# A change to a kernel

A Trainium2 kernel in raw Bass. Each change is traced through the code before it is run; then its result is given, and at the end why.

## The inputs

The reference program's inputs, by name, type and shape:

~~~text
x: float32 [32, 64, 128]
ctx_1024: float32 [32, 64, 128]
L0_xattn_Wq: float32 [128, 128]
L0_xattn_bq: float32 [128]
L0_xattn_Wk: float32 [128, 128]
L0_xattn_bk: float32 [128]
L0_xattn_Wv: float32 [128, 128]
L0_xattn_bv: float32 [128]
L0_xattn_Wo: float32 [128, 128]
L0_xattn_bo: float32 [128]
L0_ffn_w_gate: float32 [128, 8]
L0_ffn_w_g: float32 [8, 128, 176]
L0_ffn_w_u: float32 [8, 128, 176]
L0_ffn_w_d: float32 [8, 176, 128]
L1_xattn_Wq: float32 [128, 128]
L1_xattn_bq: float32 [128]
L1_xattn_Wk: float32 [128, 128]
L1_xattn_bk: float32 [128]
L1_xattn_Wv: float32 [128, 128]
L1_xattn_bv: float32 [128]
L1_xattn_Wo: float32 [128, 128]
L1_xattn_bo: float32 [128]
L1_ffn_gate_w: float32 [128, 8]
L1_ffn_W1: float32 [8, 128, 512]
L1_ffn_b1: float32 [8, 512]
L1_ffn_W2: float32 [8, 512, 128]
L1_ffn_b2: float32 [8, 128]
~~~

## The kernel

This version passes the check below. Parts that the changes do not touch are left out, as marked.

~~~python
import itertools
from contextlib import ExitStack
import numpy as np
import concourse.bass as bass
from concourse import mybir
F32 = mybir.dt.float32
F16 = mybir.dt.float16
BF16 = mybir.dt.bfloat16
U32 = mybir.dt.uint32
ALU = mybir.AluOpType
ACT = mybir.ActivationFunctionType
AX = mybir.AxisListType
P = 128
SEQ = 64
PER_TILE = P // SEQ
D = 128
HEADS = 16
HD = D // HEADS
PAIRS = HEADS // 2
QUADS = 4
QUAD = HEADS // QUADS
HALF = HEADS * SEQ // 2
VW = HD + 1
EXPERTS = 8
# ... lines 25 to 28 left out
STEPS1 = M1 // P
# ... lines 30 to 32 left out
G = 4
EPS = 1e-5
WSCALE = 1024.0
# ... lines 36 to 48 stand in the diff
        eng.wait_ge(sem, value)
def build(nc, a, out):
    tokens = a["x"].shape[0] * a["x"].shape[1]
    TILES = tokens // P
    GROUPS = TILES // G
    GT = G * P
    with ExitStack() as ctx:
        def sb(name, shape, dt):
            return ctx.enter_context(nc.sbuf_tensor(name, shape, dt))
        def sems(names, suffix=""):
            return {n: ctx.enter_context(nc.semaphore(n + suffix)) for n in names.split()}
        x = sb("x_res", [P, TILES, D], F32)
        mv = sb("mean_var", [P, TILES, 2], F32)
        rstd = sb("rstd", [P, TILES], F32)
# ... lines 63 to 69 stand in the diff
        ident = sb("ident", [P, P], F32)
        ident16 = sb("ident16", [P, P], F16)
        iota8 = sb("iota8", [P, EXPERTS], F32)
        expert_rows = sb("expert_rows", [P, HID0], F16)
        two_rows = sb("two_rows", [P, P], F16)
# ... lines 75 to 91 left out
        b2_rows = sb("b2_rows", [P, EXPERTS, D], F16)
        before16 = sb("before16", [P, P], F16)
# ... lines 94 to 106 stand in the diff
        keys = sb("keys", [P, 2, QUAD, tokens], F16)
        q_T = sb("q_T", [P, 2, tokens], F16)
# ... lines 109 to 113 left out
        rows32 = w0_words[:, 0:TILES * ROW].rearrange("p (t r) -> p t r", r=ROW)
        slots32 = w0_words[:, TILES * ROW:(TILES + 2 * LOADS) * ROW].rearrange("p (m h r) -> p m h r", m=LOADS, r=ROW)
        w12_flat = sb("w12", [P, 2 * 2 * EXPERTS * M1], F16)
        w12 = w12_flat[:, :].rearrange("p (i c n) -> p i c n", i=2, c=8)
        w1 = w12[:, :, 0:4, :].rearrange("p i c (e f) -> p i (c e) f", f=M1)
# ... lines 119 to 130 stand in the diff
        def carve(shape, dt):
            n = int(np.prod(shape)) * (4 if dt == F32 else 2) // 4
            ap = area[:, used[0]:used[0] + n]
            used[0] += n
            assert used[0] <= 13136, used
            if dt != F32:
                ap = ap.bitcast(dt)
            names = "abcd"[:len(shape)]
            if len(shape) > 1:
                ap = ap.rearrange(f"p ({' '.join(names)}) -> p {' '.join(names)}", **dict(zip(names[1:], shape[1:])))
            return ap
# ... lines 142 to 156 left out
        act_f = carve([4, GT], F32)
# ... lines 158 to 173 left out
        comb16 = carve([TILES, P], F16)
        comb_end = used[0]
        used[0] = comb_words
        pick = carve([TILES, 2, EXPERTS], F32)
        chosen16 = carve([TILES, EXPERTS], F16)
        ranked = carve([4, EXPERTS], F32)
        picked = carve([4, 2, EXPERTS], F32)
# ... lines 181 to 191 stand in the diff
        xT_now = fx[:, 0, 0:2 * P].rearrange("p (n k) -> p n k", n=2)
        xs_T = fx[:, 1, :].bitcast(F16).rearrange("p (m i k) -> p m i k", m=2, i=2)
        hid1 = area[:, 2048:6144].bitcast(F16).rearrange("p (n i k) -> p n i k", n=8, i=2)
        ys = [part[:, n, :, :] for part in (area[:, 6144:7168].rearrange("p (n h d) -> p n h d", n=4, h=2),
                                            fx[:, 2:4, :].rearrange("p g (m h d) -> p (g m) h d", m=2, h=2)) for n in range(4)]
        ps = ctx.enter_context(nc.psum_tensor("ps", [P, 8, 512], F32))
        half_bank = [ps[:, b, :].bitcast(F16) for b in range(8)]
        m_bank = ps[:, 7, 2 * P:2 * P + P // 2].bitcast(BF16)
        PARTS = ((0, 4), (4, 8), (8, 12), (12, 15), (15, 16))
        part_bank = (0, 1, 2, 3, 5)
        POOL_ROWS = 12
        s = sems("ld_x0 ld_x1 ld_x2 ld_x3 ld_c0 ld_c1 ld_c2 ld_c3 ld_w0 ld_w1 ld_k ld_s col_ps cols ids ones wt_ps wt_hi wt_lo ct_ps ct_hi ct_lo "
                 "small_hi small_lo zero st agg ag rs out_d ch0_in ch_in0 ch_in1 ch_hi ch_lo init bv bo_ps bo b2")
# ... lines 205 to 211 stand in the diff
        SUM = [F[1][f"sum{n}"] for n in range(GROUPS)]
        sorted_rows = nc.dram_tensor("sorted_rows", (EXPERTS * SLOTS + ST, ROW), U32).ap()
        expert_sums = nc.dram_tensor("expert_sums", (2 * SLOTS + MT * ST, D), F32).ap()
# ... lines 215 to 222 left out
        PIECES = len(PIECE_STEPS)
        x_dram = a["x"].rearrange("b s d -> (b s) d").rearrange("(t p) d -> p t d", p=P)
# ... lines 225 to 230 stand in the diff
            return next((p for p, (t0, t1) in enumerate(SORT_PARTS) if t == t1 + 2), None)
        def part_ranked(t):
# ... lines 233 to 235 left out
        def value_parts(j, h2):
            rows = slice(64 * h2, 64 * h2 + 64)
            f = ps[rows, 4 + j % 2, :].rearrange("p (s a h v) -> p s a h v", s=4, h=2, v=HD)[:, :, :, h2, :]
            hi, lo = (vals[rows, c, 2 * j:2 * j + 2, :, :, h2, 0:HD].rearrange("p t b a v -> p (t b) a v") for c in range(2))
# ... lines 240 to 242 left out
        def _(sp):
# ... lines 244 to 253 left out
            def place_keys(l, part):
# ... lines 255 to 259 left out
                for n in range(QUADS):
                    for j in range(QUAD):
                        rows = slice(32 * n + HD * j, 32 * n + HD * j + HD)
# ... lines 263 to 279 left out
            def load_chunk(c):
                sp.dma_start(w_stage[:, c % 2, :].rearrange("p (a b) -> p a b", b=chunks[c].shape[2]),
# ... lines 282 to 285 left out
            sp.wait_ge(s["init"], 16 * 5)
            for n in range(FILLS):
# ... lines 288 to 294 stand in the diff
            for c in range(2, len(chunks)):
                sp.wait_ge(s["ch_lo"], PIECES + 2 * (c - 1))
                load_chunk(c)
            place_keys(1, 0)
            place_keys(1, 1)
# ... lines 300 to 317 stand in the diff
            for g in range(GROUPS):
                for h in range(2):
                    t0 = G * g + 2 * h
                    sp.wait_ge(q["add"], (G + 2) * g + G + h + 1)
                    sp.dma_start(out_dram[:, t0:t0 + 2, :], x[:, t0:t0 + 2, :]).then_inc(s["out_d"], 16)
            sp.wait_ge(s["out_d"], 16 * 2 * GROUPS)
        @block.scalar
        def _(act):
# ... lines 326 to 334 left out
            def keys_high(l, g):
                n = GROUPS * l + g
                act.wait_ge(KV["k_ps"], n + 1)
                nc.scalar.activation(k_T[:, 0, g * GT:(g + 1) * GT], ps[:, 2 + g % 2, :], ACT.Identity,
                                     bias=bias16[:, 3 * l + 1:3 * l + 2]).then_inc(KV["k_hi"], 1)
            def values_high(l, j):
                act.wait_ge(KV["v_ps"], 2 * GROUPS * l + j + 1)
                for h2 in range(2):
                    hi, lo, f = value_parts(j, h2)
# ... lines 344 to 349 left out
            def queries_high(l, g):
                n = GROUPS * l + g
                act.wait_ge(KV["q_ps"], n + 1)
                nc.scalar.activation(q_T[:, 0, g * GT:(g + 1) * GT], ps[:, 7, :], ACT.Identity,
                                     bias=bias16[:, 3 * l:3 * l + 1]).then_inc(KV["q_hi"], 1)
# ... lines 355 to 358 left out
            def attention(l):
                q = A
                def step(t):
# ... lines 362 to 412 left out
            def routing_high(q, p):
                t0, t1 = PARTS[p]
# ... lines 415 to 435 left out
            def experts0():
                q = F[0]
                for n in range(N0 + 1):
# ... lines 439 to 442 left out
                    if n >= 1:
                        act.wait_ge(q["gt"], n)
                        positive_wait(act, q["down"], n - 4)
                        nc.scalar.activation(hid[:, (n - 1) % 4, 0, :], gated[:, (n - 1) % 4, :], ACT.Copy).then_inc(q["hi"], 1)
                    if n % K0 in CHUNK_STEPS:
                        c = 4 * (n // K0) + CHUNK_STEPS.index(n % K0)
                        act.wait_ge((s["ch_in0"], s["ch_in1"])[c % 2], 16 * (c // 2 + 1))
                        nc.scalar.activation(w12[:, 0, c, :], w_stage[:, c % 2, :], ACT.Copy, scale=WSCALE).then_inc(s["ch_hi"], 1)
            def experts1():
                q = F[1]
# ... lines 453 to 485 stand in the diff
                act.wait_ge(q["pr"], 4)
                for g in range(GROUPS):
                    act.wait_ge(SUM[g], 32)
                    for t in range(G * g, G * g + G):
                        nc.scalar.activation(sums[:, 1, t, :], sums[:, 1, t, :], ACT.Copy, scale=prob[:, t, 1:2]).then_inc(q["wq"], 1)
# ... lines 491 to 530 left out
        def _(pool):
# ... lines 532 to 553 left out
            def attention(l):
                q = A
                def step(t):
# ... lines 557 to 568 left out
                    if alive(t + 3):
# ... lines 570 to 576 left out
                        nc.gpsimd.tensor_tensor(m_lo, m4, m_hi, ALU.subtract).then_inc(q["ml"], 1)
                    if alive(t + 1):
                        pool.wait_ge(q["p_f"], T + 2)
                        pool.wait_ge(q["p_hi"], 2 * T + 4)
# ... lines 581 to 587 stand in the diff
                    step(t)
            def scatter(t):
                q = F[1]
                if t == 0:
                    pool.wait_ge(q["tok"], 1)
                pool.wait_ge(q["place"], next(p for p, (t0, t1) in enumerate(SORT_PARTS) if t0 <= t < t1) + 1)
# ... lines 594 to 600 stand in the diff
                nc.gpsimd.tensor_scalar(b2_hi[32:33, :, :], b2_raw[32:33, :, :], WSCALE, None, ALU.mult).then_inc(s["b2"], 1)
                pool.wait_ge(s["b2"], 33)
                nc.gpsimd.tensor_scalar(b2_raw[32:33, :, :], b2_raw[32:33, :, :], WSCALE, None, ALU.mult).then_inc(s["b2"], 1)
                pool.wait_ge(s["b2"], 34)
                nc.gpsimd.tensor_tensor(b2_rows[32:33, :, :], b2_raw[32:33, :, :], b2_hi[32:33, :, :], ALU.subtract).then_inc(s["b2"], 1)
# ... lines 606 to 626 left out
                row_normalise(1, t)
            pool.wait_ge(s["init"], 16 * (5 + FILLS + 1))
# ... lines 629 to 640 stand in the diff
        def _(dve):
            def spread(t, slot):
# ... lines 643 to 713 left out
            def attention(l):
# ... lines 715 to 733 left out
                def step(t):
# ... lines 735 to 777 left out
                    if alive(t + 3):
# ... lines 779 to 781 left out
                        for h in range(2):
                            nc.vector.tensor_reduce(mx[:, v, h * hh:(h + 1) * hh], ps[:, 2 * v + h, :].rearrange("p (h k) -> p h k", k=SEQ),
                                                    axis=AX.X, op=ALU.max).then_inc(q["mx"], 1)
                    if alive(t - 1):
                        dve.wait_ge(q["y_ps"], T)
                        nc.vector.scalar_tensor_tensor(x[:, t - 1, :], ps[:, 7, P:2 * P], inv, x[:, t - 1, :], ALU.mult, ALU.add).then_inc(q["res"], 1)
# ... lines 788 to 800 left out
            rank_steps = itertools.count(1)
            def sort_step(t):
                i = part_chosen(t)
                if i is not None:
                    choose(i)
# ... lines 806 to 811 stand in the diff
                r, n = slice(t0, t1), t1 - t0
                c = 320 + EXPERTS * (t0 % 4)
                dve.wait_ge(q["lg_ps"], t1)
                nc.vector.tensor_copy(logits[:, r, :], ps[:, 7, c:c + n * EXPERTS].rearrange("p (t e) -> p t e", e=EXPERTS)).then_inc(q["lg"], 1)
                dve.wait_ge(q["lg"], i + 1)
                for t in range(t0, t1):
# ... lines 818 to 822 left out
                nc.vector.tensor_copy(rows32[:, r, D:D + 2], top_i[:, r, 0:2]).then_inc(q["rk"], 1)
# ... lines 824 to 827 left out
                nc.vector.tensor_tensor(chosen16[:, r, :], pick[:, r, 0, :], pick[:, r, 1, :], ALU.add).then_inc(q["a16"], 1)
            def locate(i):
                q = F[1]
                t0, t1 = SORT_PARTS[i]
# ... lines 832 to 836 left out
                nc.vector.tensor_tensor(bases[:, (i + 1) % 2, :], ps[:, 7, 384:392], base, ALU.add).then_inc(q["bs"], 1)
                dve.wait_ge(q["rk"], next(rank_steps))
                nc.vector.tensor_tensor(picked[:, 0:n, :, :], pick[:, r, :, :], ranked[:, 0:n, :].unsqueeze(2).broadcast_to([P, n, 2, EXPERTS]),
                                        ALU.mult).then_inc(q["rk"], 1)
                dve.wait_ge(q["rk"], next(rank_steps))
                with nc.allow_low_precision(reason="row numbers, whole and below 2 ** 15"):
                    nc.vector.tensor_reduce(place[:, r, :], picked[:, 0:n, :, :], axis=AX.X, op=ALU.add).then_inc(q["place"], 1)
                dve.wait_ge(q["place"], i + 1)
                dve.wait_ge(q["bs"], i + 1)
            def sort_rows():
# ... lines 847 to 890 stand in the diff
                nc.vector.scalar_tensor_tensor(w_out[c][:, 1, r], w_stage0[c][:, r], WSCALE, w_out[c][:, 0, r],
                                               ALU.mult, ALU.subtract).then_inc(s["ch_lo"], 1)
# ... lines 893 to 921 left out
                nc.vector.tensor_tensor(comb, one_hot[:, 0, :, :], one_hot[:, 1, :, :], ALU.add).then_inc(q["cb"], 1)
                dve.wait_ge(q["cb"], 1)
                for col in (HI_ROW, HI2_ROW):
                    nc.vector.tensor_copy(comb16[:, :, col:col + EXPERTS], comb).then_inc(q["c16"], 1)
# ... lines 926 to 929 left out
                nc.vector.tensor_copy(combT[:, 0:tokens // 2], half_bank[6]).then_inc(q["ct_d"], 1)
# ... lines 931 to 934 left out
            def rank(q, p):
                t0, t1 = PARTS[p]
# ... lines 937 to 945 left out
            def low(q, p):
                t0, t1 = PARTS[p]
# ... lines 948 to 959 left out
                    nc.vector.tensor_tensor(gated[:, n % 4, :], ps[:, 4 + n % 2, :], act_f[:, n % 4, :], ALU.mult).then_inc(q["gt"], 1)
# ... lines 961 to 982 left out
                for t in range(G):
                    mean_var(t)
# ... lines 985 to 1012 stand in the diff
                    for t in range(G * g, G * g + G):
                        nc.vector.scalar_tensor_tensor(x[:, t, :], sums[:, 0, t, :], prob[:, t, 0:1], x[:, t, :], ALU.mult, ALU.add).then_inc(q["add"], 1)
                    for h in range(2):
                        t0 = G * g + 2 * h
                        dve.wait_ge(q["add"], (G + 2) * g + G + h)
                        dve.wait_ge(q["wq"], t0 + 2)
                        nc.vector.tensor_tensor(x[:, t0:t0 + 2, :], x[:, t0:t0 + 2, :], sums[:, 1, t0:t0 + 2, :], ALU.add).then_inc(q["add"], 1)
# ... lines 1020 to 1060 left out
        def _(pe):
            def three(dst, lhs, rhs, start=True, stop=True, **kw):
                pe.matmul(dst, lhs[0], rhs[0], start=start, stop=False, **kw)
                pe.matmul(dst, lhs[0], rhs[1], start=False, stop=False, **kw)
                return pe.matmul(dst, lhs[1], rhs[0], start=False, stop=stop, **kw)
# ... lines 1066 to 1277 left out
            def routing(l):
# ... lines 1279 to 1288 left out
                for t in range(TILES):
                    c = (t % 8) * P
                    mm = pe.transpose(half_bank[6 + t // 8][:, c:c + P], comb16[:, t, :], ident16[:, :])
                    if t % 8 == 7:
                        mm.then_inc(q["ct_ps"], 1)
            def down(dst, h, w, first, last):
                for t in range(G):
                    r = slice(t * P, (t + 1) * P)
                    mm = three(dst[:, r], (h[:, 0, r], h[:, 1, r]), w, start=first and t == 0, stop=last, skip_group_check=True)
# ... lines 1298 to 1309 left out
            def experts0():
                q = F[0]
                pe.wait_ge(q["ct_d"], 1)
                for n in range(N0 + LAG0):
# ... lines 1314 to 1323 left out
                    if n >= LAG0:
                        j = n - LAG0
                        pe.wait_ge(q["lo"], j + 1)
                        g, f = divmod(j, STEPS0)
                        if f == 0 and g >= 2:
                            pe.wait_ge(q["res"], g)
                        down(ps[:, 6 + g % 2, :], hid[:, j % 4, :, :],
                             (wd[:, 0, f * P:(f + 1) * P], wd[:, 1, f * P:(f + 1) * P]), f == 0, f == STEPS0 - 1).then_inc(q["down"], 1)
# ... lines 1332 to 1385 stand in the diff
            transpose_weights(0)
            pe.wait_ge(s["ld_k"], 16 * 6)
# ... lines 1388 to 1418 left out
def constants():
    rows = np.zeros((P, HID0), np.float16)
    for r in (HI_ROW, LO_ROW):
        rows[r + np.arange(HID0) // M0, np.arange(HID0)] = 1
    two = np.zeros((P, P), np.float16)
    two[[0, 32]] = 1
# ... lines 1425 to 1437 stand in the diff
    earlier = (lane < np.arange(P)[None, :]).astype(np.float16)
    p, c = np.arange(P)[:, None], np.arange(HALF)[None, :]
    minus = -((p % 32 < 2 * QUAD) & (p // 32 % 2 == c // (HALF // 2)) & (p % QUAD == c // SEQ % QUAD)).astype(np.float16)
    return {"minus_ones": minus, "table": table, "filler": fill.reshape(P, 4 * ROW), "before16": earlier, "ident": np.eye(P, dtype=np.float32), "expert_rows": rows, "two_rows": two,
            "iota8": np.broadcast_to(np.arange(EXPERTS, dtype=np.float32), (P, EXPERTS)).copy()}
# ... lines 1443 to 1455 left out
~~~

## The check

Each version is built for the chip and then run in the instruction-level simulator with its race detector on. The run must end, and the outputs must be finite and agree with the reference within bounds. A version can fail by a data race, a semaphore race, a deadlock, NaN or inf, wrong values, a read of memory that it has not written, or a refusal by the build. The simulator fills memory that was never written with NaN and refuses most reads of bytes that still belong to an earlier tile. The race detector takes semaphore waits and drains, with what follows from them, as order. Queue order serves between TensorE's matmuls and transposes, except in the row-tile case below; on another engine it does not order a compute instruction's write after an earlier compute instruction's read, whatever the distance. It also counts as data races, when nothing orders them, two engines on one PSUM bank and 32-partition quadrant, reads included; two matmuls from different row tiles of one tiling mode into one bank and quadrant; and two Pool instructions in which different Q7 cores both read or both write the same 16 partitions, the cores being counted from each operand's start partition. A wait on an engine's compute instruction covers its earlier compute instructions. Most reads of SBUF or PSUM bytes last written under another tensor's name are refused, padding included.

## Change 1, to the kernel above

~~~diff
--- before.py
+++ after.py
@@ -36,13 +36,20 @@
 ASCALE = 16.0
 ROW = D + 4
 SLOTS = 2048
-ST = 256
-MT = 23
+ST = 128
+PAIR = 2 * ST
+EARLY = 10
+MT0 = 12
+MT1 = 28
+MT = MT0 + MT1
+NP0 = MT0 // 2
+NP = MT // 2
+LAST = NP - 1
 LOADS = 4
 OUTS = 8
 FILLS = 16
-SORT_PARTS = ((0, 4), (4, 8), (8, 10), (10, 12), (12, 14), (14, 15), (15, 16))
-TABLE = 192
+SORT_PARTS = ((0, 4), (4, 8), (8, EARLY), (EARLY, 12), (12, 14), (14, 15), (15, 16))
+TABLE = 202
 HI_ROW, LO_ROW, HI2_ROW = 0, 32, 64
 def positive_wait(eng, sem, value):
     if not isinstance(value, int) or value > 0:
@@ -63,7 +70,6 @@
         mv_now = sb("mv_now", [P, 2 * G, 2], F32)
         act_warm = sb("act_warm", [P, 2], F32)
         zero_eps = sb("zero_eps", [P, 2], F32)
-        b1_now = sb("b1_now", [P, STEPS1, MT], F32)
         minus_half = sb("minus_half", [P, 1], F32)
         stats = sb("stats", [P, 2 * G, 6], F32)
         wait_carrier = sb("wait_carrier", [P, 2], F32)
@@ -94,13 +100,13 @@
         every16 = sb("every16", [P, P], F16)
         table = sb("table", [P, TABLE], F32)
         token_id = table[:, 0:16]
-        multiples = table[:, 16:24]
-        lane = table[:, 24:25]
-        tile_id = table[:, 25:25 + MT]
-        spare_row = table[:, 48:48 + 2 * MT].rearrange("p (j h) -> p j h", h=2)
-        tile_first = table[:, 168:168 + MT]
-        upto = table[:, 96:160].rearrange("p (a b) -> p a b", b=EXPERTS)
-        first_row = table[:, 160:168]
+        multiples = table[:, 16:32]
+        lane = table[:, 32:33]
+        tile_id = table[:, 33:33 + MT1]
+        tile_first = table[:, 61:61 + MT1]
+        spare_row = table[:, 89:89 + MT].rearrange("p (j h) -> p j h", h=2)
+        upto = table[:, 129:193].rearrange("p (a b) -> p a b", b=EXPERTS)
+        first_row = table[:, 193:201]
         filler_rows = sb("filler_rows", [P, 4 * ROW], F32)
         shift = sb("shift", [P, TILES], F32)
         ctx_T = sb("ctx_T", [P, 2, tokens], F16)
@@ -119,12 +125,13 @@
         w2 = w12[:, :, 4:8, :].rearrange("p i c (e j d) -> p i (c e) j d", j=STEPS1, d=D)
         w_stage = sb("w_stage", [P, 2, 2 * M1], F32)
         b1_rows = w_stage[0:EXPERTS, 0, 0:M1]
+        b1_now = w_stage[:, 1, 0:STEPS1 * MT].rearrange("p (f j) -> p f j", f=STEPS1)
         b2_raw = q_T[0:33, :, :].rearrange("p i n -> p (i n)").bitcast(F32)[:, 0:EXPERTS * D].rearrange("p (e d) -> p e d", e=EXPERTS)
         b2_hi = q_T[0:33, 1, 0:EXPERTS * D].rearrange("p (e d) -> p e d", e=EXPERTS)
         sums = keys[:, :, :, :].rearrange("p i j k -> p (i j k)").bitcast(F32)[:, 0:2 * TILES * D].rearrange("p (c t d) -> p c t d", c=2, d=D)
         filler = filler_rows[:, :].bitcast(U32).unsqueeze(1).broadcast_to([P, 2, 4 * ROW])
-        passed = expert_rows[:, 0:2 * MT * EXPERTS].bitcast(F32).rearrange("p (t e) -> p t e", e=EXPERTS)
-        weighed = expert_rows[:, 2 * MT * EXPERTS:4 * MT * EXPERTS].bitcast(F32).rearrange("p (t e) -> p t e", e=EXPERTS)
+        passed = expert_rows[:, 0:2 * MT1 * EXPERTS].bitcast(F32).rearrange("p (t e) -> p t e", e=EXPERTS)
+        weighed = expert_rows[:, 2 * MT1 * EXPERTS:4 * MT1 * EXPERTS].bitcast(F32).rearrange("p (t e) -> p t e", e=EXPERTS)
         w_stage0 = [w12_flat[:, :].bitcast(F32)[:, n * HID0:(n + 1) * HID0] for n in range(3)]
         area = sb("area", [P, 13136], F32)
         used = [0]
@@ -181,11 +188,15 @@
         place = carve([TILES, 2], F32).bitcast(U32)
         bases = carve([2, EXPERTS], F32)
         counts, tiles_of, ends = (carve([EXPERTS], F32) for n in range(3))
-        spans = carve([EXPERTS, 8], F32)
+        spans = carve([EXPERTS, 16], F32)
+        spans8 = carve([EXPERTS, EXPERTS], F32)
+        done = carve([EXPERTS + 1], F32)
+        done_step, left, begin = (carve([EXPERTS], F32) for n in range(3))
+        first_done = carve([1], F32)
         tile_e, tile_n, tile_row = (carve([MT], F32) for n in range(3))
         expert_i, row_i = (carve([MT], F32).bitcast(U32) for n in range(2))
         own_e = carve([MT], F32)
-        to_row = carve([MT, 2], F32).bitcast(U32)
+        to_row = carve([NP, 2], F32).bitcast(U32)
         own, to_now = (carve([2, 2], F32) for n in range(2))
         assert used[0] <= comb_end
         used[0] = comb_end
@@ -205,7 +216,7 @@
         KV = sems("k_ps k_hi k_lo v_ps v_hi v_lo kd0 kd1 xh xt_ps xt q_ps q_hi q_lo", "_kv")
         A = sems("s_half s_ps mx mh ml mt_ps mt fold ex p_ps p_hi p_f p_lo p_lop o_ps rd on ot_ps ot y_ps res", "_a")
         F = [sems("xh xt_ps xt_hi lg_ps lg top idx ex pr up act hi lo down "
-                  + ("xd xt_lo oh cb c16 ct_ps ct_a ct_d res t1 gt", "a16 rk_ps rk bs place tbl b1_ps b1 slots_ps xs_hi xs_lo gate y "
+                  + ("xd xt_lo oh cb c16 ct_ps ct_a ct_d res t1 gt", "sa a16 rk_ps rk bs place tbl b1_ps b1 slots_ps xs_hi xs_lo gate y "
                      "tok nm wq sc ld0 ld1 ld2 ld3 so0 so1 so2 so3 so4 so5 so6 so7 sum0 sum1 sum2 sum3 add")[l], f"_f{l}") for l in range(2)]
         LD = [F[1][f"ld{n}"] for n in range(LOADS)]
         SO = [F[1][f"so{n}"] for n in range(OUTS)]
@@ -225,6 +236,14 @@
         c_dram = a["ctx_1024"].rearrange("b s d -> (b s) d").rearrange("(t p) d -> p t d", p=P)
         out_dram = out.rearrange("b s d -> (b s) d").rearrange("(t p) d -> p t d", p=P)
         W_NAMES = [f"L{l}_xattn_W{n}" for l in range(2) for n in "qkvo"]
+        def halves(j):
+            return range(1) if j == LAST else range(2)
+        def width(j):
+            return ST * len(halves(j))
+        def rows_loaded(j):
+            return 16 * sum(len(halves(i)) for i in range(j % LOADS, j + 1, LOADS))
+        def rows_stored(n, before=NP):
+            return 16 * sum(len(halves(i)) for i in range(n, before, OUTS))
         def alive(t):
             return not isinstance(t, int) or 0 <= t < TILES
         def part_chosen(t):
@@ -288,7 +307,7 @@
                 r = slice(EXPERTS * SLOTS // FILLS * n, EXPERTS * SLOTS // FILLS * (n + 1))
                 sp.dma_start(sorted_rows[r, :].rearrange("(p m r) w -> p m (r w)", p=P, m=2), filler).then_inc(s["init"], 16)
             sp.dma_start(sorted_rows[EXPERTS * SLOTS:EXPERTS * SLOTS + ST, :].rearrange("(p r) w -> p (r w)", p=P),
-                         filler_rows[:, 0:2 * ROW].bitcast(U32)).then_inc(s["init"], 16)
+                         filler_rows[:, 0:ROW].bitcast(U32)).then_inc(s["init"], 16)
             sp.wait_ge(A["s_ps"], TILES)
             for r in (0, 32):
                 sp.dma_start(b2_raw[r:r + 1, :, :], a["L1_ffn_b2"].rearrange("(o e) d -> o e d", o=1)).then_inc(s["b2"], 16)
@@ -300,18 +319,23 @@
             sp.wait_ge(s["ch_lo"], PIECES + 2 * len(chunks))
             sp.dma_start(b1_rows, a["L1_ffn_b1"]).then_inc(s["b2"], 16)
             q = F[1]
+            def first_row_of(j, h):
+                return sp.value_load(row_i[0:1, 2 * j + h:2 * j + h + 1], min_val=0, max_val=EXPERTS * SLOTS)
             sp.wait_ge(q["tbl"], 2)
-            rows = [sp.value_load(row_i[0:1, j:j + 1], min_val=0, max_val=EXPERTS * SLOTS) for j in range(LOADS)]
-            sp.wait_ge(q["sc"], 2 * 16 * TILES)
-            for j in range(MT):
+            rows = [[first_row_of(j, h) for h in halves(j)] for j in range(LOADS)]
+            sp.wait_ge(q["sa"], 2 * 16 * EARLY)
+            for j in range(NP):
+                if j == NP0:
+                    sp.wait_ge(q["tbl"], 5)
+                    sp.wait_ge(q["sc"], 2 * 16 * (TILES - EARLY))
                 if j >= LOADS:
                     sp.wait_ge(q["slots_ps"], j - LOADS + 1)
                     sp.wait_ge(q["gate"], j - LOADS + 1)
-                    rows.append(sp.value_load(row_i[0:1, j:j + 1], min_val=0, max_val=EXPERTS * SLOTS))
-                row = rows[j]
-                sp.dma_start(slots32[:, j % LOADS, :, :].bitcast(U32), sorted_rows[bass.ds(row, ST), :].rearrange("(p h) w -> p h w", h=2)).then_inc(LD[j % LOADS], 16)
+                    rows.append([first_row_of(j, h) for h in halves(j)])
+                for h in halves(j):
+                    sp.dma_start(slots32[:, j % LOADS, h, :].bitcast(U32), sorted_rows[bass.ds(rows[j][h], ST), :]).then_inc(LD[j % LOADS], 16)
             for n in range(OUTS):
-                sp.wait_ge(SO[n], 32 * len(range(n, MT, OUTS)))
+                sp.wait_ge(SO[n], rows_stored(n))
             for g in range(GROUPS):
                 sp.dma_start(sums[:, 0, G * g:G * (g + 1), :],
                              expert_sums[0:SLOTS, :].rearrange("(p t) d -> p t d", p=P)[:, G * g:G * (g + 1), :]).then_inc(SUM[g], 16)
@@ -453,33 +477,45 @@
                 def slots_high(j):
                     act.wait_ge(q["slots_ps"], j + 1)
                     positive_wait(act, q["up"], 2 * j - 2)
-                    nc.scalar.activation(xs_T[:, j % 2, 0, :], ps[:, 4 + j % 2, 0:ST], ACT.Copy).then_inc(q["xs_hi"], 1)
+                    nc.scalar.activation(xs_T[:, j % 2, 0, 0:width(j)], ps[:, 4 + j % 2, 0:width(j)], ACT.Copy).then_inc(q["xs_hi"], 1)
                 def weigh(j):
                     act.wait_ge(q["down"], j + 1)
-                    positive_wait(act, SO[j % OUTS], 32 * (j // OUTS))
-                    nc.scalar.activation(ys[j % OUTS], ps[:, 6 + j % 2, 0:ST].rearrange("p (h d) -> p h d", h=2), ACT.Copy,
+                    positive_wait(act, SO[j % OUTS], rows_stored(j % OUTS, j))
+                    n = len(halves(j))
+                    nc.scalar.activation(ys[j % OUTS][:, 0:n, :], ps[:, 6 + j % 2, 0:width(j)].rearrange("p (h d) -> p h d", h=n), ACT.Copy,
                                          scale=1 / WSCALE).then_inc(q["y"], 1)
-                act.wait_ge(q["b1_ps"], 1)
-                nc.scalar.activation(b1_now[:, :, :], ps[:, 3, 0:STEPS1 * MT].rearrange("p (f j) -> p f j", f=STEPS1), ACT.Copy).then_inc(q["b1"], 1)
+                def first_biases(part):
+                    t0, t1 = ((0, MT0), (MT0, MT))[part]
+                    act.wait_ge(q["b1_ps"], part + 1)
+                    nc.scalar.activation(b1_now[:, :, t0:t1], ps[:, (3, 6)[part], PAIR:PAIR + STEPS1 * (t1 - t0)].rearrange("p (f j) -> p f j", f=STEPS1),
+                                         ACT.Copy).then_inc(q["b1"], 1)
+                first_biases(0)
                 slots_high(0)
                 slots_high(1)
                 act.wait_ge(q["b1"], 1)
-                for j in range(MT):
+                for j in range(NP):
+                    if j == NP0:
+                        act.wait_ge(q["b1"], 2)
                     for u in range(2):
                         n = 2 * j + u
                         act.wait_ge(q["up"], n + 1)
                         positive_wait(act, q["lo"], n - 3)
                         for f in range(2):
-                            nc.scalar.activation(act_f[:, n % 4, f * ST:(f + 1) * ST], ps[:, n % 4, f * ST:(f + 1) * ST], ACT.Gelu,
-                                                 bias=b1_now[:, 2 * u + f, j:j + 1], scale=1 / WSCALE).then_inc(q["act"], 1)
-                    if j + 2 < MT:
+                            for h in halves(j):
+                                r = slice(f * PAIR + h * ST, f * PAIR + h * ST + ST)
+                                mm = nc.scalar.activation(act_f[:, n % 4, r], ps[:, n % 4, r], ACT.Gelu,
+                                                          bias=b1_now[:, 2 * u + f, 2 * j + h:2 * j + h + 1], scale=1 / WSCALE)
+                        mm.then_inc(q["act"], 1)
+                    if j + 2 < NP:
                         slots_high(j + 2)
+                    if j == NP0 - 2:
+                        first_biases(1)
                     if j >= 2:
                         weigh(j - 2)
-                weigh(MT - 2)
-                weigh(MT - 1)
+                weigh(NP - 2)
+                weigh(NP - 1)
                 for n in range(OUTS):
-                    act.wait_ge(SO[n], 32 * len(range(n, MT, OUTS)))
+                    act.wait_ge(SO[n], rows_stored(n))
                 for g in range(GROUPS):
                     act.dma_start(sums[:, 1, G * g:G * (g + 1), :],
                                   expert_sums[SLOTS:2 * SLOTS, :].rearrange("(p t) d -> p t d", p=P)[:, G * g:G * (g + 1), :]).then_inc(SUM[g], 16)
@@ -581,7 +617,7 @@
                         positive_wait(pool, q["o_ps"], T)
                         nc.gpsimd.tensor_tensor(pT[:, (t + 1) % 2, 1, 4:8, :].rearrange("p a b -> p (a b)"), p_f[:, (t + 1) % 2, :],
                                                 pT[:, (t + 1) % 2, 0, 4:8, :].rearrange("p a b -> p (a b)"), ALU.subtract).then_inc(q["p_lop"], 1)
-                    if l == 1 and TILES // 2 <= t < TILES:
+                    if l == 1 and TILES // 2 <= t <= TILES:
                         scatter(t - TILES // 2)
                 pool.wait_ge(KV["q_ps"], GROUPS * (l + 1))
                 for t in range(-3, TILES + 2):
@@ -594,7 +630,7 @@
                 pool.wait_ge(q["xh"], t + 1)
                 for c in range(2):
                     nc.gpsimd.indirect_dma_start(out=sorted_rows, out_offset=bass.IndirectOffsetOnAxis(ap=place[:, t, c:c + 1], axis=0),
-                                                 in_=rows32[:, t, :].bitcast(U32), in_offset=None).then_inc(q["sc"], 16)
+                                                 in_=rows32[:, t, :].bitcast(U32), in_offset=None).then_inc(q["sa"] if t < EARLY else q["sc"], 16)
             def output_bias_rows():
                 pool.wait_ge(s["b2"], 32)
                 nc.gpsimd.tensor_scalar(b2_rows[0:1, :, :], b2_raw[0:1, :, :], WSCALE, None, ALU.mult)
@@ -629,12 +665,12 @@
             nc.gpsimd.tensor_copy(rows32[:, :, D + 2], token_id).then_inc(F[1]["tok"], 1)
             attention(1)
             q = F[1]
-            for t in range(TILES // 2, TILES):
+            for t in range(TILES // 2 + 1, TILES):
                 scatter(t)
-            for j in range(MT):
+            for j in range(NP):
                 pool.wait_ge(q["gate"], j + 1)
                 pool.wait_ge(q["y"], j + 1)
-                for h in range(2):
+                for h in halves(j):
                     nc.gpsimd.indirect_dma_start(out=expert_sums, out_offset=bass.IndirectOffsetOnAxis(ap=to_row[:, j, h:h + 1], axis=0),
                                                  in_=ys[j % OUTS][:, h, :], in_offset=None).then_inc(SO[j % OUTS], 16)
         @block.vector
@@ -806,6 +842,12 @@
                 i = part_ranked(t)
                 if i is not None:
                     locate(i)
+                if t == EARLY + 3:
+                    early_counts()
+                if t == EARLY + 4:
+                    early_tiles()
+                if t == EARLY + 5:
+                    early_rows()
             def choose(i):
                 q = F[1]
                 t0, t1 = SORT_PARTS[i]
@@ -847,44 +889,87 @@
                 q = F[1]
                 for t in range(TILES + 1, TILES + 4):
                     sort_step(t)
-                tile_table(q)
                 dve.wait_ge(q["top"], TILES)
                 nc.vector.tensor_tensor(diff, top_v[:, :, 1], top_v[:, :, 0], ALU.subtract).then_inc(q["pr"], 1)
+            def shares():
+                q = F[1]
                 dve.wait_ge(q["ex"], 1)
                 nc.vector.tensor_scalar(diff, prob[:, :, 1], 1.0, None, ALU.add).then_inc(q["pr"], 1)
                 dve.wait_ge(q["pr"], 2)
                 nc.vector.reciprocal(prob[:, :, 0], diff).then_inc(q["pr"], 1)
                 dve.wait_ge(q["pr"], 3)
                 nc.vector.tensor_tensor(prob[:, :, 1], prob[:, :, 1], prob[:, :, 0], ALU.mult).then_inc(q["pr"], 1)
-            def tile_table(q):
-                over_e = lambda ap: ap.unsqueeze(1).broadcast_to([P, MT, EXPERTS])
-                over_t = lambda ap: ap.unsqueeze(2).broadcast_to([P, MT, EXPERTS])
+            over_e = lambda ap, n: ap.unsqueeze(1).broadcast_to([P, n, EXPERTS])
+            over_t = lambda ap, n: ap.unsqueeze(2).broadcast_to([P, n, EXPERTS])
+            def whole_tiles(into):
+                q = F[1]
+                nc.vector.tensor_tensor(spans, counts.unsqueeze(2).broadcast_to([P, EXPERTS, 16]),
+                                        multiples.unsqueeze(1).broadcast_to([P, EXPERTS, 16]), ALU.is_gt).then_inc(q["rk"], 1)
+                dve.wait_ge(q["rk"], next(rank_steps))
+                nc.vector.tensor_reduce(into, spans, axis=AX.X, op=ALU.add).then_inc(q["rk"], 1)
+                dve.wait_ge(q["rk"], next(rank_steps))
+            def last_tiles(number):
+                q = F[1]
+                nc.vector.tensor_tensor(spans8, upto, number.unsqueeze(1).broadcast_to([P, EXPERTS, EXPERTS]), ALU.mult).then_inc(q["rk"], 1)
+                dve.wait_ge(q["rk"], next(rank_steps))
+                nc.vector.tensor_reduce(ends, spans8, axis=AX.X, op=ALU.add).then_inc(q["rk"], 1)
+                dve.wait_ge(q["rk"], next(rank_steps))
+            def tile_experts(t0, n):
+                q = F[1]
+                nc.vector.tensor_tensor(passed[:, 0:n, :], over_t(tile_id[:, 0:n], n), over_e(ends, n), ALU.is_ge).then_inc(q["rk"], 1)
+                dve.wait_ge(q["rk"], next(rank_steps))
+                nc.vector.tensor_reduce(tile_e[:, t0:t0 + n], passed[:, 0:n, :], axis=AX.X, op=ALU.add).then_inc(q["rk"], 1)
+                dve.wait_ge(q["rk"], next(rank_steps))
+                nc.vector.tensor_scalar(expert_i[:, t0:t0 + n], tile_e[:, t0:t0 + n], EXPERTS - 1.0, None, ALU.min).then_inc(q["tbl"], 1)
+            def tile_rows(t0, n, step):
+                q = F[1]
+                nc.vector.tensor_tensor(weighed[:, 0:n, :], passed[:, 0:n, :], over_e(step, n), ALU.mult).then_inc(q["rk"], 1)
+                dve.wait_ge(q["rk"], next(rank_steps))
+                nc.vector.tensor_reduce(tile_n[:, 0:n], weighed[:, 0:n, :], axis=AX.X, op=ALU.add).then_inc(q["rk"], 1)
+                dve.wait_ge(q["rk"], next(rank_steps))
+                nc.vector.scalar_tensor_tensor(tile_n[:, 0:n], tile_n[:, 0:n], -float(ST), tile_first[:, 0:n], ALU.mult, ALU.add).then_inc(q["rk"], 1)
+                dve.wait_ge(q["rk"], next(rank_steps))
+                nc.vector.scalar_tensor_tensor(tile_row[:, 0:n], tile_e[:, t0:t0 + n], float(SLOTS), tile_n[:, 0:n], ALU.mult, ALU.add).then_inc(q["rk"], 1)
+                dve.wait_ge(q["rk"], next(rank_steps))
+                nc.vector.tensor_scalar(row_i[:, t0:t0 + n], tile_row[:, 0:n], first_done if t0 else 0.0, float(EXPERTS * SLOTS),
+                                        ALU.add, ALU.min).then_inc(q["tbl"], 1)
+                nc.vector.tensor_scalar(own_e[:, t0:t0 + n], tile_e[:, t0:t0 + n], EXPERTS - 1.0, lane, ALU.min, ALU.is_equal).then_inc(q["tbl"], 1)
+            def early_counts():
+                q = F[1]
+                nc.vector.scalar_tensor_tensor(counts, bases[:, 1, :], 1.0 - ST, first_row, ALU.add, ALU.subtract).then_inc(q["rk"], 1)
+                dve.wait_ge(q["rk"], next(rank_steps))
+                nc.vector.memset(done[:, EXPERTS:EXPERTS + 1], 0.0).then_inc(q["rk"], 1)
+                dve.wait_ge(q["rk"], next(rank_steps))
+                whole_tiles(tiles_of)
+            def early_tiles():
+                q = F[1]
+                last_tiles(tiles_of)
+                nc.vector.tensor_tensor(begin, ends, tiles_of, ALU.subtract).then_inc(q["rk"], 1)
+                dve.wait_ge(q["rk"], next(rank_steps))
+                tile_experts(0, MT0)
+            def early_rows():
+                q = F[1]
+                nc.vector.tensor_scalar(begin, begin, float(MT0), None, ALU.min).then_inc(q["rk"], 1)
+                dve.wait_ge(q["rk"], next(rank_steps))
+                nc.vector.scalar_tensor_tensor(done[:, 0:EXPERTS], ends, float(MT0), begin, ALU.min, ALU.subtract).then_inc(q["rk"], 1)
+                dve.wait_ge(q["rk"], next(rank_steps))
+                nc.vector.tensor_tensor(done_step, done[:, 1:EXPERTS + 1], done[:, 0:EXPERTS], ALU.subtract).then_inc(q["rk"], 1)
+                dve.wait_ge(q["rk"], next(rank_steps))
+                nc.vector.tensor_scalar(first_done, done[:, 0:1], float(ST), None, ALU.mult).then_inc(q["rk"], 1)
+                dve.wait_ge(q["rk"], next(rank_steps))
+                tile_rows(0, MT0, tiles_of)
+            def late_table():
+                q = F[1]
                 nc.vector.tensor_tensor(counts, bases[:, len(SORT_PARTS) % 2, :], first_row, ALU.subtract).then_inc(q["rk"], 1)
                 dve.wait_ge(q["rk"], next(rank_steps))
-                nc.vector.tensor_tensor(spans, counts.unsqueeze(2).broadcast_to([P, EXPERTS, 8]),
-                                        multiples.unsqueeze(1).broadcast_to([P, EXPERTS, 8]), ALU.is_gt).then_inc(q["rk"], 1)
-                dve.wait_ge(q["rk"], next(rank_steps))
-                nc.vector.tensor_reduce(tiles_of, spans, axis=AX.X, op=ALU.add).then_inc(q["rk"], 1)
-                dve.wait_ge(q["rk"], next(rank_steps))
-                nc.vector.tensor_tensor(spans, upto, tiles_of.unsqueeze(1).broadcast_to([P, EXPERTS, EXPERTS]), ALU.mult).then_inc(q["rk"], 1)
-                dve.wait_ge(q["rk"], next(rank_steps))
-                nc.vector.tensor_reduce(ends, spans, axis=AX.X, op=ALU.add).then_inc(q["rk"], 1)
-                dve.wait_ge(q["rk"], next(rank_steps))
-                nc.vector.tensor_tensor(passed, over_t(tile_id), over_e(ends), ALU.is_ge).then_inc(q["rk"], 1)
-                dve.wait_ge(q["rk"], next(rank_steps))
-                nc.vector.tensor_reduce(tile_e, passed, axis=AX.X, op=ALU.add).then_inc(q["rk"], 1)
-                dve.wait_ge(q["rk"], next(rank_steps))
-                nc.vector.tensor_scalar(expert_i, tile_e, EXPERTS - 1.0, None, ALU.min).then_inc(q["tbl"], 1)
-                nc.vector.tensor_tensor(weighed, passed, over_e(tiles_of), ALU.mult).then_inc(q["rk"], 1)
-                dve.wait_ge(q["rk"], next(rank_steps))
-                nc.vector.tensor_reduce(tile_n, weighed, axis=AX.X, op=ALU.add).then_inc(q["rk"], 1)
-                dve.wait_ge(q["rk"], next(rank_steps))
-                nc.vector.scalar_tensor_tensor(tile_n, tile_n, -float(ST), tile_first, ALU.mult, ALU.add).then_inc(q["rk"], 1)
-                dve.wait_ge(q["rk"], next(rank_steps))
-                nc.vector.scalar_tensor_tensor(tile_row, tile_e, float(SLOTS), tile_n, ALU.mult, ALU.add).then_inc(q["rk"], 1)
-                dve.wait_ge(q["rk"], next(rank_steps))
-                nc.vector.tensor_scalar(row_i, tile_row, float(EXPERTS * SLOTS), None, ALU.min).then_inc(q["tbl"], 1)
-                nc.vector.tensor_scalar(own_e, tile_e, EXPERTS - 1.0, lane, ALU.min, ALU.is_equal).then_inc(q["tbl"], 1)
+                whole_tiles(tiles_of)
+                nc.vector.tensor_tensor(left, tiles_of, done[:, 0:EXPERTS], ALU.subtract).then_inc(q["rk"], 1)
+                dve.wait_ge(q["rk"], next(rank_steps))
+                nc.vector.tensor_tensor(begin, left, done_step, ALU.subtract).then_inc(q["rk"], 1)
+                dve.wait_ge(q["rk"], next(rank_steps))
+                last_tiles(left)
+                tile_experts(MT0, MT1)
+                tile_rows(MT0, MT1, begin)
             def chunk0_low(n):
                 c, r = n // 2, slice(n % 2 * HID0 // 2, (n % 2 + 1) * HID0 // 2)
                 dve.wait_ge(s["ch_hi"], n + 1)
@@ -985,28 +1070,35 @@
             def experts1():
                 q = F[1]
                 def arrive(j):
-                    m = j % LOADS
+                    m, n = j % LOADS, len(halves(j))
                     dve.wait_ge(q["xs_hi"], j + 1)
-                    nc.vector.tensor_tensor(xs_T[:, j % 2, 1, :], ps[:, 4 + j % 2, 0:ST], xs_T[:, j % 2, 0, :], ALU.subtract).then_inc(q["xs_lo"], 1)
-                    dve.wait_ge(LD[m], 16 * (j // LOADS + 1))
-                    nc.vector.tensor_scalar(own[:, j % 2, :], slots32[:, m, :, D], tile_e[:, j:j + 1], -float(SLOTS), ALU.is_equal, ALU.mult).then_inc(q["rk"], 1)
+                    nc.vector.tensor_tensor(xs_T[:, j % 2, 1, 0:width(j)], ps[:, 4 + j % 2, 0:width(j)], xs_T[:, j % 2, 0, 0:width(j)],
+                                            ALU.subtract).then_inc(q["xs_lo"], 1)
+                    dve.wait_ge(LD[m], rows_loaded(j))
+                    nc.vector.tensor_tensor(own[:, j % 2, 0:n], slots32[:, m, 0:n, D], tile_e[:, 2 * j:2 * j + n], ALU.is_equal).then_inc(q["rk"], 1)
                     dve.wait_ge(q["rk"], next(rank_steps))
-                    nc.vector.tensor_tensor(to_now[:, j % 2, :], own[:, j % 2, :], slots32[:, m, :, D + 2], ALU.add).then_inc(q["rk"], 1)
+                    nc.vector.scalar_tensor_tensor(to_now[:, j % 2, 0:n], own[:, j % 2, 0:n], -float(SLOTS), slots32[:, m, 0:n, D + 2],
+                                                   ALU.mult, ALU.add).then_inc(q["rk"], 1)
                     dve.wait_ge(q["rk"], next(rank_steps))
-                    nc.vector.tensor_tensor(to_row[:, j, :], to_now[:, j % 2, :], spare_row[:, j, :], ALU.min).then_inc(q["gate"], 1)
-                dve.wait_ge(q["tbl"], 3)
+                    nc.vector.tensor_tensor(to_row[:, j, 0:n], to_now[:, j % 2, 0:n], spare_row[:, j, 0:n], ALU.min).then_inc(q["gate"], 1)
                 arrive(0)
                 arrive(1)
-                for j in range(MT):
+                for j in range(NP):
                     for u in range(2):
                         n = 2 * j + u
-                        dve.wait_ge(q["act"], 2 * n + 2)
+                        dve.wait_ge(q["act"], n + 1)
                         positive_wait(dve, q["down"], (n - 8) // 2 + 1 if n >= 8 else 0)
-                        nc.vector.tensor_copy(hid1[:, n % 8, 0, :], act_f[:, n % 4, :]).then_inc(q["hi"], 1)
+                        w = width(j)
+                        a_now, h_hi, h_lo = (ap.rearrange("p (f k) -> p f k", f=2)[:, :, 0:w]
+                                             for ap in (act_f[:, n % 4, :], hid1[:, n % 8, 0, :], hid1[:, n % 8, 1, :]))
+                        nc.vector.tensor_copy(h_hi, a_now).then_inc(q["hi"], 1)
                         dve.wait_ge(q["hi"], n + 1)
-                        nc.vector.tensor_tensor(hid1[:, n % 8, 1, :], act_f[:, n % 4, :], hid1[:, n % 8, 0, :], ALU.subtract).then_inc(q["lo"], 1)
-                    if j + 2 < MT:
+                        nc.vector.tensor_tensor(h_lo, a_now, h_hi, ALU.subtract).then_inc(q["lo"], 1)
+                    if j + 2 < NP:
                         arrive(j + 2)
+                    if j == 0:
+                        late_table()
+                        shares()
                 dve.wait_ge(q["pr"], 4)
                 for g in range(GROUPS):
                     dve.wait_ge(SUM[g], 32)
@@ -1332,54 +1424,65 @@
             def experts1():
                 q = F[1]
                 def turn(j):
-                    pe.wait_ge(LD[j % LOADS], 16 * (j // LOADS + 1))
+                    pe.wait_ge(LD[j % LOADS], rows_loaded(j))
                     positive_wait(pe, q["xs_lo"], j - 1)
-                    for h in range(2):
+                    for h in halves(j):
                         mm = pe.transpose(ps[:, 4 + j % 2, h * P:(h + 1) * P], slots32[:, j % LOADS, h, 0:D], ident[:, :])
                     mm.then_inc(q["slots_ps"], 1)
                 def up(j, e):
                     pe.wait_ge(q["xs_lo"], j + 1)
                     for u in range(2):
                         n = 2 * j + u
-                        positive_wait(pe, q["act"], 2 * (n - 3))
-                        for f2 in range(2):
-                            f = 2 * u + f2
-                            fs = slice(f * P, (f + 1) * P)
-                            mm = three(ps[:, n % 4, f2 * ST:(f2 + 1) * ST], (w1[:, 0, e, fs], w1[:, 1, e, fs]),
-                                       (xs_T[:, j % 2, 0, :], xs_T[:, j % 2, 1, :]))
+                        positive_wait(pe, q["act"], n - 3)
+                        for h in halves(j):
+                            for f2 in range(2):
+                                f = 2 * u + f2
+                                fs = slice(f * P, (f + 1) * P)
+                                r = slice(h * ST, h * ST + ST)
+                                mm = three(ps[:, n % 4, f2 * PAIR + h * ST:f2 * PAIR + h * ST + ST], (w1[:, 0, e[h], fs], w1[:, 1, e[h], fs]),
+                                           (xs_T[:, j % 2, 0, r], xs_T[:, j % 2, 1, r]))
                         mm.then_inc(q["up"], 1)
                 def down(j, e):
                     positive_wait(pe, q["y"], j - 1)
+                    if j == NP0 - 4:
+                        first_biases(1)
                     dst = [ps[:, 6 + j % 2, h * P:(h + 1) * P] for h in range(2)]
-                    for h in range(2):
-                        pe.matmul(dst[h], two_rows[:, :], b2_rows[:, e, :], start=(h == 0), stop=False, skip_group_check=True)
+                    for h in halves(j):
+                        pe.matmul(dst[h], two_rows[:, :], b2_rows[:, e[h], :], start=(h == 0), stop=False, skip_group_check=True)
                     for f in range(STEPS1):
                         n = 2 * j + f // 2
                         if f % 2 == 0:
                             pe.wait_ge(q["lo"], n + 1)
-                        w = (w2[:, 0, e, f, :], w2[:, 1, e, f, :])
-                        for h in range(2):
+                        for h in halves(j):
+                            w = (w2[:, 0, e[h], f, :], w2[:, 1, e[h], f, :])
                             r = slice((2 * (f % 2) + h) * P, (2 * (f % 2) + h + 1) * P)
                             mm = three(dst[h], (hid1[:, n % 8, 0, r], hid1[:, n % 8, 1, r]), w,
                                        start=False, stop=(f == STEPS1 - 1), skip_group_check=True)
                     mm.then_inc(q["down"], 1)
-                pe.wait_ge(q["tbl"], 1)
+                def first_biases(part):
+                    t0, t1 = ((0, MT0), (MT0, MT))[part]
+                    pe.wait_ge(q["tbl"], 3 * part + 3)
+                    for f in range(STEPS1):
+                        c = PAIR + f * (t1 - t0)
+                        mm = pe.matmul(ps[:, (3, 6)[part], c:c + t1 - t0], b1_rows[:, f * P:(f + 1) * P], own_e[0:EXPERTS, t0:t1], start=True, stop=True)
+                    mm.then_inc(q["b1_ps"], 1)
+                def load_experts(j):
+                    if j == NP0:
+                        pe.wait_ge(q["tbl"], 4)
+                    return [pe.value_load(expert_i[0:1, 2 * j + h:2 * j + h + 1], min_val=0, max_val=EXPERTS - 1) for h in halves(j)]
                 pe.wait_ge(s["ch_lo"], PIECES + 2 * len(chunks))
                 pe.wait_ge(s["b2"], 51)
-                experts = [pe.value_load(expert_i[0:1, 0:1], min_val=0, max_val=EXPERTS - 1)]
-                pe.wait_ge(q["tbl"], 3)
-                for f in range(STEPS1):
-                    mm = pe.matmul(ps[:, 3, f * MT:(f + 1) * MT], b1_rows[:, f * P:(f + 1) * P], own_e[0:EXPERTS, :], start=True, stop=True)
-                mm.then_inc(q["b1_ps"], 1)
+                first_biases(0)
+                experts = [load_experts(0)]
                 turn(0)
                 turn(1)
                 pe.wait_ge(q["b1"], 1)
-                for j in range(MT + 2):
-                    if j < MT:
-                        if j + 1 < MT:
-                            experts.append(pe.value_load(expert_i[0:1, j + 1:j + 2], min_val=0, max_val=EXPERTS - 1))
+                for j in range(NP + 2):
+                    if j < NP:
+                        if j + 1 < NP:
+                            experts.append(load_experts(j + 1))
                         up(j, experts[j])
-                        if j + 2 < MT:
+                        if j + 2 < NP:
                             turn(j + 2)
                     if j >= 2:
                         down(j - 2, experts[j - 2])
@@ -1425,13 +1528,13 @@
     table = np.zeros((P, TABLE), np.float32)
     lane = np.arange(P)[:, None]
     table[:, 0:16] = SLOTS + 16 * lane + np.arange(16)
-    table[:, 16:24] = ST * np.arange(8)
-    table[:, 24] = lane[:, 0]
-    table[:, 25:25 + MT] = np.arange(MT)
-    table[:, 48:48 + 2 * MT] = 2 * SLOTS + P * np.arange(2 * MT) + lane
-    table[:, 96:160] = (np.arange(8)[None, :] <= np.arange(8)[:, None]).reshape(-1)
-    table[:, 160:168] = SLOTS * np.arange(8)
-    table[:, 168:168 + MT] = ST * np.arange(MT)
+    table[:, 16:32] = ST * np.arange(16)
+    table[:, 32] = lane[:, 0]
+    table[:, 33:33 + MT1] = np.arange(MT1)
+    table[:, 61:61 + MT1] = ST * np.arange(MT1)
+    table[:, 89:89 + MT] = 2 * SLOTS + P * np.arange(MT) + lane
+    table[:, 129:193] = (np.arange(8)[None, :] <= np.arange(8)[:, None]).reshape(-1)
+    table[:, 193:201] = SLOTS * np.arange(8)
     fill = np.zeros((P, 4, ROW), np.float32)
     fill[:, :, D:D + 2] = 255
     fill[:, :, D + 2] = 2 ** 20
~~~

### Trace

1. The diff, hunk by hunk.
- Constants: ST 256→128, tiles paired (PAIR 256), EARLY=10, MT0=12, MT1=28, MT=40, NP0=6, NP=20, LAST=19, TABLE 202.
- `b1_now` moves into `w_stage[:, 1, 0:160]`; the `table` columns are re-laid; `passed`/`weighed` are sized by MT1.
- Carves: `spans` [8,16], `spans8`, `done`, `done_step`, `left`, `begin`, `first_done`; `to_row` [NP,2].
- Semaphore `sa` is added; helpers `halves`, `width`, `rows_loaded`, `rows_stored`.
- SP: filler tail, two loads per pair, waits on `sa`, then `tbl` 5 and `sc`.
- ACT: `first_biases` in two parts (banks 3 and 6), gelu per half, `act` once per n.
- Pool: one scatter moves into attention; `sa`/`sc` split; loop over NP.
- DVE: early table inside sort steps, late table and `shares` after j=0 of experts1.
- PE: experts per half, `first_biases(part)`, `load_experts`.
- Host: table values.

2. Table columns: 16+16=32, 33, 33+28=61, 61+28=89, 89+40=129, 129+64=193, 193+8=201 ≤ 202. Host and kernel slices agree. The LAST row of pairs uses `spare_row` pair 19, column 0 only, so nothing is out of range.

3. Carve space. pick 256, chosen16 64, ranked 32, picked 64, place 32, bases 16, three of 8 = 24: 488 words. Then spans 128, spans8 64, done 9, three of 8 = 24, first_done 1, tile_* 120, expert_i/row_i 80, own_e 40, to_row 40, own/to_now 8: 1002 words. `comb16` alone holds 16*128 fp16 = 1024 words before `comb_end`. The setting of `comb_words` is left out; if it stands at or before comb16's start, the assert holds.

4. Are the tile counts enough? Early rows number 10*128*2 = 2560. Whole early tiles are at least (2560 − 8*127)/128 > 12, so at least 13, and the 12 taken are all full of early rows. All tiles together are at most floor((4096 + 8*127)/128) = 39. With 12 done, 27 remain, and pair 19 has one half: 39 tiles. `early_counts` uses `count - 127`, so `is_gt` against 128*m gives floor(count/128). At most 10 early and 16 late spans per expert fit the 16 multiples. The counts close.

5. Which `bases` does the early table read? SORT_PARTS[2] = (8,10); `locate(2)` writes `bases[:, 3 % 2]` = 1. `choose(2)` falls at t=12 by `t == t1 + 2`; the line for `part_ranked` is left out, and t=13 fits EARLY+3. `locate(4)`, the next writer of slot 1, has t1=14 and comes later, after `early_counts`. Late: i=6 writes slot 1, and `len(SORT_PARTS) % 2` = 1. Agreed.

6. `rk` pairing. Each new DVE step pairs one `then_inc(q["rk"], 1)` with one `next(rank_steps)`: whole_tiles 2/2, last_tiles 2/2, tile_experts 2/2, tile_rows 4/4, early_counts 2/2, early_tiles 1/1, early_rows 4/4, late_table 3/3, arrive 2/2. `tile_experts` and `tile_rows` give `tbl` 1, 2, 3 early and 4, 5, 6 late. SP waits 2 and 5, PE waits 3 and 6 (`3 * part + 3`) and 4 at NP0. All match their producers.

7. Loads while late scatters are in flight? SP loads j=0..5 after `sa` ≥ 320 = 2*16*10, exactly the scatters with t<10. Those 12 tiles hold only early rows, and late places lie past them. At j=6 SP waits `sc` ≥ 192 = 2*16*6. The rows are disjoint by address. LD counts: j=0 gives 32, j=4 gives 64; j=19 in slot 3 gives 16*9 = 144, all full counts.

8. Deadlock? DVE reaches `late_table` after j=0 and `arrive(2)`, needing only loads 0–2. SP load 6 needs `tbl` 5, and slots_ps 3 and gate 3, which follow. PE turn(6) stands in loop trip 4. No cycle appears.

9. `b1_now` in `w_stage`: who used half 1 last? PE waits `ch_lo` at PIECES + 2*len(chunks) before `first_biases(0)`, and ACT waits `b1_ps` 1, so the weight chunk's readers have finished. Part 0 is written before gelu j=0; part 1 is waited for by `act.wait_ge(q["b1"], 2)` at j=6. That closes.

10. Bank 3, part 0. PE writes `ps[:, 3, 256:304]`, ACT copies it after `b1_ps` ≥ 1. PE next touches bank 3 in up at n=3, after `pe.wait_ge(q["b1"], 1)`. The write waits for the read, so no conflict here.

11. Bank 6, part 1. PE calls it in `down` when `j == NP0 - 4`, that is down(2), in loop trip 4. `positive_wait(pe, q["y"], j - 1)` waits y ≥ 1, so weigh(0) has left bank 6. Four matmuls then write bank 6, columns 256 to 367, and the last gives `b1_ps` 2.
The very next PE instruction is `pe.matmul(dst[h], two_rows[:, :], b2_rows[:, e[h], :], start=(h == 0), ...)` with dst `ps[:, 6 + j % 2, ...]` = bank 6 for j=2, columns 0 to 255. Does any wait separate the two?

12. ACT side: at j = NP0 − 2 = 4, after slots_high(6), `first_biases(1)` waits `b1_ps` ≥ 2 and reads `ps[:, 6, 256:368]` on all 128 partitions, giving `b1` 2. PE waits on `b1` only once, for 1, before its loop. After the b1 matmuls the next PE wait is `pe.wait_ge(q["lo"], n + 1)` with n=4, so lo ≥ 5. DVE's lo 5 needs act 5, which is ACT's j=2 work, well before this read. Next is lo ≥ 6, also j=2. Neither waits for the ACT read.
The first wait that covers it is down(4)'s y ≥ 3, since weigh(2) follows the read on ACT. So all of down(2)'s matmuls are unordered against ACT's read of the same bank and the same four quadrants. The columns are disjoint, but the Trainium skill's PSUM page says a different address in one bank and quadrant still collides, and that TensorE write against ScalarE read at once is `PSUM_COLLISION`.

13. Could the read be forced before down(2)? No: it waits for `b1_ps` 2, which PE issues just before those matmuls. Could it be forced after? ACT's wait precedes `weigh(2)`'s `down` ≥ 3, so the read does not wait for down(2). Unordered both ways, on every schedule.
The `start=True` of down(2) clears bits, not data, so the b1 values themselves would survive; the fault is the bank conflict, not a lost bias.

14. Remaining places. `rows_stored(j % 8, j)`: j=8 gives 32, j=16 gives 64, right. The hid1 slices `(f k)` with w=128 for j=19 read only written columns, and down uses r for h=0 only. `up` reuse: n−3 `act` increments, one per n, free bank n%4. `shares` waits `ex`, whose ACT producer is left out but is not placed by this diff.

15. Weighing. Counts, semaphores and memory reuse close as far as printed. Steps 11 to 13 give one certain fault: PE's down(2) matmuls into bank 6 against ACT's copy of the second bias part out of bank 6, with no wait between. The forecast is that the race detector reports a PSUM bank conflict there.

Verdict before the run: it fails with a data race (chance of passing: 6 in 100).

### Result

The version failed with a data race.

~~~text
PsumBankConflict: PSUM bank conflict (core 0): Activation READ(ps) and the earlier PE WRITE(ps) both use PSUM bank 6, partitions 0-31, and nothing orders them: the earlier instruction is PE instruction #3667 and engine Activation is only synchronized with PE instructions through #3652.
Prior Instruction I-10704 :  PE Matmult out=[dt.float32@ps_set+3072:[[4096, 128], [1, 128]]] in=[dt.float16@w12_set:R[PE_tmp_10702][[16384, 128], [1, 128]], dt.float16@area_set+9216:[[26272, 128], [1, 128]]] start_tensor_calc=False stop_tensor_calc=False tile_size=(128, 128) tile_position=(0, 0) 
Current Instruction I-1999 : ACT Activation wait:S[b1_ps_f1]>=2 out=[dt.float32@w_stage_set+1036:[[2048, 128], [40, 4], [1, 28]]] in=[dt.float32@ps_set+3328:[[4096, 128], [1, 112]], 0, 1, 0] func=ActivationFunctionType.Copy  update:S[b1_f1]++1
~~~

## Trying a fix

Steps 11 to 13 found this fault. The prior write, PE Matmult I-10704 at `ps_set+3072`, is down(2) in bank 6; Activation I-1999, waiting for `b1_ps` 2, reads columns 256 to 367 there. A PE wait for `b1` 2 before the next matmul supplies the missing order.

~~~diff
--- before.py
+++ after.py
@@ -1447,4 +1447,5 @@
                     if j == NP0 - 4:
                         first_biases(1)
+                        pe.wait_ge(q["b1"], 2)
                     dst = [ps[:, 6 + j % 2, h * P:(h + 1) * P] for h in range(2)]
                     for h in halves(j):
~~~

The bank 6 matmuls of down(2) now follow the bias copy. The new wait could deadlock, but ACT reaches that copy with up 10, lo 6 and `slots_ps` 7, all supplied by PE work through turn(6) and by DVE work that needs only down(0). PE has issued these before down(2), so no cycle appears. The later tiles were not reached by the failed run and may hide another fault; this is the main risk. Chance of passing: 86 in 100.

The patched version passed the check.

The run confirms that `pe.wait_ge(q["b1"], 2)` orders `down(2)` after the copy and closes no cycle; it was not run on a chip. The patch cures the fault and gives up the overlap of `down(2)` with ACT's j=4 work before the copy. The forecast's "DVE work that needs only down(0)" is false: that DVE work needs no `down`, while ACT's `weigh(0)` and `weigh(1)` need `down` 1 and 2.

## Why change 1 failed

The Trainium skill's PSUM page gives the rule: a TensorE write against a ScalarE read of one bank and quadrant collides even at disjoint columns, with mostly wrong data read, so a chip is harmed if the two overlap in time (not run). In the kernel before the change, the one bias copy read bank 3, and PE waited for `b1` before its loop, so no matmul could meet the copy.

The trace in hindsight. Steps 11 to 13 decided it and hold. Recounted, y ≥ 3 in `down(4)` is indeed the first PE wait past the read: `up(6)` asks `act` only up to 10, reached at ACT's j=4 before the copy. Step 3 rested on the left-out `comb_words`, step 5 on the left-out `part_ranked`, and step 14 on the left-out producer of `ex`. The patched version passed with only the added PE wait, which settles those three doubts for the simulator.

To carry over. When a change parks a small result in spare columns of a PSUM bank that another matmul group uses, check by bank and quadrant, not by column, that the reader is ordered against that group's next writes as well as its own producer.
